# A change to a kernel

A Trainium2 kernel in raw Bass. Each change is traced through the code before it is run; then its result is given, and at the end why.

## The inputs

From the reference program:

~~~python
kernel_name = 'mk_decoder_preln_d2_seqx_r4_bd7a96'
~~~

The reference program's inputs, by name, type and shape:

~~~text
x: float32 [16, 256, 256]
ctx_1024: float32 [16, 77, 256]
mask_Bx1xSxS2_ff0: float32 [16, 1, 256, 77]
mask_SxS2_ik0: int32 [256, 77]
L0_attn_Wq: float32 [256, 256]
L0_attn_Wk: float32 [256, 256]
L0_attn_Wv: float32 [256, 256]
L0_attn_Wo: float32 [256, 256]
L0_attn_bo: float32 [256]
L0_xattn_wq: float32 [256, 16, 16]
L0_xattn_wk: float32 [256, 16, 16]
L0_xattn_wv: float32 [256, 16, 16]
L0_xattn_wo: float32 [16, 16, 256]
L0_ffn_gate_w: float32 [16, 256]
L0_ffn_w1: float32 [16, 256, 512]
L0_ffn_w2: float32 [16, 512, 256]
L1_attn_Wq: float32 [512, 256]
L1_attn_Wkv_down: float32 [64, 256]
L1_attn_Wk_up: float32 [512, 64]
L1_attn_Wv_up: float32 [512, 64]
L1_attn_Wo: float32 [256, 512]
L1_xattn_Wq: float32 [256, 256]
L1_xattn_bq: float32 [256]
L1_xattn_Wk: float32 [256, 256]
L1_xattn_bk: float32 [256]
L1_xattn_Wv: float32 [256, 256]
L1_xattn_bv: float32 [256]
L1_xattn_Wo: float32 [256, 256]
L1_xattn_bo: float32 [256]
L1_ffn_w_gate: float32 [768, 256]
L1_ffn_w_up: float32 [768, 256]
L1_ffn_w_down: float32 [256, 768]
~~~

## The kernel

This version passes the check below. Parts that the changes do not touch are left out, as marked.

~~~python
import numpy as np
import concourse.bass as bass
from concourse import mybir
from collections import namedtuple
from contextlib import ExitStack
F32 = mybir.dt.float32
BF16 = mybir.dt.bfloat16
I32 = mybir.dt.int32
U32 = mybir.dt.uint32
I16 = mybir.dt.int16
U16 = mybir.dt.uint16
ALU = mybir.AluOpType
# ... lines 13 to 18 left out
T = 512
NT = T // 128
NB = T // S
NG = B * S // T
E, TOPK = 16, 2
CAP = int(1.25 * B * S * TOPK / E)
SLOTS = E * CAP
# ... lines 26 to 50 left out
class Norm:
    def __init__(self, nc, ctx, tag):
        sb = lambda name, shape: ctx.enter_context(nc.sbuf_tensor(f"{tag}_{name}", shape, F32))
# ... lines 54 to 63 left out
        before = NT * n if before is None else before
# ... lines 65 to 81 left out
    def tensor(self, p, q, n, banks, ident, before=None):
        before = NT * n if before is None else before
        for j in range(NT):
            p.wait_ge(q.ln_h, before + j + 1)
            for c in range(2):
                t = p.transpose(banks[c][:, 128 * j:128 * j + 128], self.h[:, j, 128 * c:128 * c + 128], ident)
# ... lines 88 to 128 left out
def layer0(nc, ctx, c, io, dr):
    st = ExitStack()
    with st:
        def sb(name, shape, dt=F32):
            return st.enter_context(nc.sbuf_tensor("a_" + name, shape, dt))
        P = c.banks
        ident = c.ident[:, :]
# ... lines 136 to 141 left out
        wg = sb("wg", [128, 2, E])
# ... lines 143 to 147 left out
        before = sb("before", [128, 128], BF16)
        ones = sb("ones", [128, 128], BF16)
        eid = sb("eid", [128, E])
        carry = sb("carry", [128, E])
# ... lines 152 to 163 left out
        h2 = [sb(f"h2_{k}", [128, NT, D]) for k in range(2)]
        hT0 = early[7].rearrange("p (u t) -> p u t", u=2)
        hT1 = sb("hT1", [128, 2, T])
        hT2 = hT1
        ex = [w[:, :, :].rearrange("p c n -> p (c n)")[:, 1024:1024 + T] for w in (c.wuT, c.wgT)]
        pk = early[4].rearrange("p (u t) -> p u t", u=2)
        pkm = [[c.expert_x[:, 1024 * (2 * k + e):1024 * (2 * k + e) + 1024].rearrange("p (u t) -> p u t", u=2) for e in range(2)] for k in range(2)]
        pq = [c.expert_w[2][:, 1024 * k:1024 * k + 1024].rearrange("p (u t) -> p u t", u=2) for k in range(2)]
        pkt = c.wuT[:, :, :].rearrange("p c n -> p (c n)")[:, 0:NB * 2 * 128].rearrange("p (b u n) -> p b u n", b=NB, u=2)
        vpad = [c.expert_w[k].rearrange("p (j h d) -> p j h d", j=NT, h=H) for k in range(2)]
        state = [early[2 + k].rearrange("p (b u h d) -> p b u h d", b=NB, u=2, h=8) for k in range(2)]
        A = c.hT_all[:, 0, 0:2048].rearrange("p (r e k t) -> p r e k t", r=RG, e=2, k=2)
        oT = sb("oT", [128, 4, T])
        rden = sb("rden", [128, NT, H])
        at = c.wgT[:, :, :].rearrange("p c n -> p (c n)")[:, 0:NT * D].rearrange("p (j n) -> p j n", j=NT)
        aT = c.wdT[:, :, :].rearrange("p f n -> p (f n)")[:, 0:2 * T].rearrange("p (u t) -> p u t", u=2)
        ctxT = sb("ctxT", [128, 2, NB, S2])
        amask = [sb(f"amask_{k}", [128, NT, S2]) for k in range(2)]
        xqT = sb("xqT", [128, 2, T])
        xkm = [sb(f"xkm_{k}", [128, 2, NB, 2, S2]) for k in range(2)]
        xvpad = [sb(f"xvpad_{k}", [S2, NB, H, 32]) for k in range(2)]
        L = [sb(f"L_{k}", [128, H, S2]) for k in range(2)]
        Lm = [sb(f"Lm_{k}", [128, H]) for k in range(2)]
        PT = sb("PT", [S2, H, S])
        oxT = oT
        zeros = h2[1][:, :, :].rearrange("p j n -> p (j n)")
        NZ = SLOTS // 512
        xrden = sb("xrden", [128, NT, H])
        xat, axT = at, aT
        later = c.later
        ctx_w = {n: c.expert_x[:, 2048 + 512 * k:2048 + 512 * k + 512].rearrange("p (c n) -> p c n", n=D) for k, n in enumerate(("Wq", "Wk", "Wv", "Wo"))}
        ctx_x = [c.expert_x[:, 308 * k:308 * k + 308].rearrange("p (u b k) -> p u b k", u=2, b=NB) for k in range(NEARLY)]
# ... lines 196 to 202 stand in the diff
        topf = sb("topf", [128, NT, TOPK])
        oh = sb("oh", [128, TOPK, NT, E])
        M = sb("M", [128, NT + 1, E], BF16)
        rank = sb("rank", [128, NT, E])
        pick = sb("pick", [128, TOPK, NT, E])
        r = sb("r", [128, TOPK, NT])
        valid = sb("valid", [128, TOPK, NT])
        slot = sb("slot", [128, TOPK, NT])
        drop = sb("drop", [128, TOPK, NT])
        slot_s = sb("slot_s", [128, TOPK, NT], I32)
        slot_g = sb("slot_g", [128, TOPK, NT], I32)
        prob = sb("prob", [128, TOPK, NT])
        psum2 = sb("psum2", [128, NT])
        wt = sb("wt", [128, TOPK, NT])
        q = signals(nc, st, "a_w a_pool a_dve xin_in xr_in ctx_in mask_in x2_stored stored zeroed "
                            "st0 st1 st2 mo0 mo1 mo2 ve0 ve1 ve2 rs0 rs1 rs2 sh0 sh1 sh2 h0 h1 h2 "
                            "front_made front_kept feat_ready km_ready xb_ready den_ready xden_ready "
                            "Lm_ready sub_ready exp_ready lg_ready top_ready topi_ready router kept_m eneg slots_ready "
                            "made0 made1 made2 made3 kept0 kept1 kept2 kept3 l_in l_made l_kept l_out_kept")
        stat_s, mom_s, var_s, rstd_s, h_s = ((q.st0, q.st1, q.st2), (q.mo0, q.mo1, q.mo2), (q.ve0, q.ve1, q.ve2),
                                             (q.rs0, q.rs1, q.rs2), (q.h0, q.h1, q.h2))
        shift_s = (q.sh0, q.sh1, q.sh2)
        made, kept = (q.made0, q.made1, q.made2, q.made3), (q.kept0, q.kept1, q.kept2, q.kept3)
        scattered = c.scattered
        x_rows = io["x"].rearrange("(i j p) n -> i p j n", p=128, j=NT)
        y_rows = dr["x_a"].rearrange("(i j p) n -> i p j n", p=128, j=NT)
        ctx_cols = io["ctxT"].rearrange("(i b) (c p) k -> i c p b k", b=NB, p=128)
        mask_rows = io["mask_Bx1xSxS2_ff0"].rearrange("(i j p) k -> i p j k", p=128, j=NT)
        slot_rows = dr["slots_in"].rearrange("(a p r) n -> a p (r n)", p=128, r=4)
        FIRST, LAST = -2 * NS + 2, (NG + 4) * NS + 2
        def group_step(t):
            return t // NS, t % NS
        def there(i):
            return 0 <= i < NG
        def turned(j):
            return tuple(f"xt{j}_{n}" for n in range(RG))
        UNITS = {0: (("xtok0", -3), ("xtok1", -3), ("k0", 1), ("k1", 1), ("tok2", -1), ("tok3", -1), ("xq1", -2)),
# ... lines 240 to 247 stand in the diff
        place, used, front, turn_of = {}, [0, 0, 0, 0], {}, 0
        for t in range(FIRST, LAST):
            g, s = group_step(t)
            if s % 2 == 0 and there(g):
                front["lin", g, s // 2] = len(front)
            if s % 2 and there(g - 2):
                front["x", g - 2, s // 2] = len(front)
            for name, ahead in UNITS[s]:
                if there(g + ahead):
                    k = turn_of % 4
                    place[name, g + ahead] = (k, used[k])
                    used[k] += 1
                    turn_of += 1
        def bank(name, i):
            return P[4 + place[name, i][0]]
        def room(e, name, i):
            k, n = place[name, i]
            if n:
                e.wait_ge(kept[k], n)
        def full(name, i):
            return made[place[name, i][0]]
        def wait_full(e, name, i):
            k, n = place[name, i]
            e.wait_ge(made[k], n + 1)
        def freed(name, i):
            return kept[place[name, i][0]]
        def wait_kept(e, name, i):
            k, n = place[name, i]
            e.wait_ge(kept[k], n + 1)
        def position(h):
            return 4 * (h % 8 // 2) + 2 * (h // 8) + h % 2
        LATER = {79: "xk0", 80: "xv0 xk1", 82: "xv1", 83: "xm0", 84: "vo0", 85: "xm1 vo1", 86: "xk2 xv2", 87: "xk3",
# ... lines 280 to 291 left out
        weights = ((wk, io["L0_attn_Wk"]), (wq, io["L0_attn_Wq"]), (wv, io["L0_attn_Wv"]),
                   (wo, io["L0_attn_Wo"]), (xwq, io["L0_xattn_wq"]), (xwk, io["L0_xattn_wk"]),
                   (xwv, io["L0_xattn_wv"]), (xwo, io["L0_xattn_wo"]), (wg, io["L0_ffn_gate_w"]))
        NLOAD = len(weights) + 1
        NDVE, NROUTER, NPOOL = 7, 20, 23
        with nc.Block() as block:
            @block.sync
            def _(s):
# ... lines 300 to 316 left out
                for t in range(FIRST, LAST):
# ... lines 318 to 335 left out
                    if k == 6 and there(g - 3):
                        wait_kept(s, "xproj0", g - 3)
                        wait_kept(s, "xproj1", g - 3)
# ... lines 339 to 366 left out
            def _(g_):
# ... lines 368 to 373 left out
                p.iota(eid[:, :], [[1, E]], base=0, channel_multiplier=0, allow_small_or_imprecise_dtypes=True).then_inc(q.a_pool, 1)
# ... lines 375 to 449 left out
            def _(p):
# ... lines 451 to 453 left out
                def scores(i, w):
                    b, u = w // 2, w % 2
                    f = front["lin", i, w]
                    if w == 0:
                        p.wait_ge(q.km_ready, 4 * i + 4)
                        wait_kept(p, "q0", i)
                        wait_kept(p, "q1", i)
# ... lines 461 to 485 left out
                def values(i, w):
# ... lines 487 to 491 left out
                    room(p, name, i)
# ... lines 493 to 502 left out
                    x.then_inc(full(name, i), 1)
                def turn_norm(n, i, h):
                    for u, half in enumerate("ab"):
                        name = f"turn{n}{half}"
                        room(p, name, i)
                        for j in range(NT):
                            p.wait_ge(h_s[n], NT * i + j + 1)
                            x = p.transpose(bank(name, i)[:, 128 * j:128 * j + 128], h[:, j, 128 * u:128 * u + 128], ident)
                        x.then_inc(full(name, i), 1)
                def columns(name, i, w, src, m):
                    room(p, name, i)
                    for u in range(2):
                        x = p.matmul(bank(name, i)[:, :], w[:, u, 128 * m:128 * m + 128], src[:, u, :], start=(u == 0), stop=(u == 1))
                    x.then_inc(full(name, i), 1)
                def v_rows(i, a):
                    name = f"v{a}"
                    room(p, name, i)
# ... lines 520 to 523 left out
                    x.then_inc(full(name, i), 1)
                def key_rows(i):
                    wait_kept(p, "k0", i)
                    wait_kept(p, "k1", i)
                    room(p, "pkt", i)
                    for b in range(NB):
                        for u in range(2):
                            x = p.transpose(bank("pkt", i)[:, 128 * (2 * b + u):128 * (2 * b + u) + 128], pk[:, u, S * b:S * b + 128], ident)
                    x.then_inc(full("pkt", i), 1)
                def states(i, b):
# ... lines 534 to 536 left out
                    room(p, name, i)
# ... lines 538 to 540 left out
                    x.then_inc(full(name, i), 1)
                def to_tokens(name, i, src, j):
                    room(p, name, i)
                    for u in range(4):
                        x = p.transpose(bank(name, i)[:, 128 * u:128 * u + 128], src[:, u, 128 * j:128 * j + 128], ident)
                    x.then_inc(full(name, i), 1)
                def to_columns(name, i, src, b):
                    room(p, name, i)
                    for j in (2 * b, 2 * b + 1):
                        for u in range(2):
                            x = p.transpose(bank(name, i)[:, S * u + 128 * (j % 2):S * u + 128 * (j % 2) + 128], src[:, j, 128 * u:128 * u + 128], ident)
                    x.then_inc(full(name, i), 1)
                def project(name, i, src, w, b):
                    room(p, name, i)
# ... lines 555 to 558 left out
                    x.then_inc(full(name, i), 1)
                def x_keys(i):
                    p.wait_ge(q.ctx_in, 32 * (i + 1))
                    room(p, "xk", i)
                    for m in range(2):
                        for u in range(2):
                            x = p.matmul(bank("xk", i)[:, KX * m:KX * m + KX], xwk[:, u, 128 * m:128 * m + 128],
                                         ctxT[:, u, :, :].rearrange("p b k -> p (b k)"), start=(u == 0), stop=(u == 1))
                    x.then_inc(full("xk", i), 1)
                def x_rows_v(i):
                    room(p, "xv", i)
                    for b in range(NB):
                        for u in range(2):
                            x = p.matmul(bank("xv", i)[0:S2, D * b:D * b + D], ctxT[:, u, b, :], xwv[:, u, :], start=(u == 0), stop=(u == 1))
                    x.then_inc(full("xv", i), 1)
                def x_turn(i, j):
                    n = NT * i + j
                    p.wait_ge(q.exp_ready, n + 1)
                    for rg in range(RG):
                        name = f"xt{j}_{rg}"
                        room(p, name, i)
                        for k in range(4):
                            x = p.transpose(bank(name, i)[0:S2, 128 * k:128 * k + 128], L[n % 2][:, 4 * rg + k, :], ident)
                        x.then_inc(full(name, i), 1)
                def x_values(i, b):
                    for j in (2 * b, 2 * b + 1):
                        for rg in range(RG):
                            wait_kept(p, f"xt{j}_{rg}", i)
                    wait_kept(p, "xv", i)
                    for half, tag in enumerate("ab"):
                        name = f"xval{b}{tag}"
                        room(p, name, i)
                        for k in range(2):
                            for hh in range(4):
                                h = 8 * half + 4 * k + hh
                                x = p.matmul(bank(name, i)[32 * hh:32 * hh + 32, S * k:S * k + S], xvpad[i % 2][:, b, h, :], PT[:, position(h), :],
                                             start=True, stop=True, tile_position=(0, 32 * hh))
                        x.then_inc(full(name, i), 1)
# ... lines 597 to 611 stand in the diff
                    B_ = later_bank(name, j)
                    if n == 0:
                        p.wait_ge(q.l_in, 16 * (11 + 2 * NEARLY))
                        p.wait_ge(q.front_kept, 4 * front["x", NG - 1, NT - 1] + 4)
                    if n >= 4:
                        wait_later_kept(p, later_units[n - 4][:2], int(later_units[n - 4][2:]))
                    if name == "xk":
                        x = context_columns(p, B_, ctx_w["Wk"], ctx_x[j])
                    elif name == "xv":
                        x = context_columns(p, B_, ctx_w["Wv"], ctx_x[j])
                    elif name == "xm":
                        wait_later_kept(p, "xk", j)
                        x = context_scores(p, B_, ctx_w["Wq"], c.second["bq"], kbT[j % 2])
                    else:
                        wait_later_kept(p, "xv", j)
                        x = context_outputs(p, B_, ctx_w["Wo"], vbT[j % 2])
                    x.then_inc(q.l_made, 1)
                def ranks(i):
                    p.wait_ge(q.kept_m, i + 1)
                    room(p, "rank", i)
                    B_ = bank("rank", i)
                    p.matmul(B_[:, 0:NT * E + E], before[:, :], M[:, :, :], start=True, stop=False, skip_group_check=True)
                    for k in range(1, NT + 1):
                        x = p.matmul(B_[:, E * k:E * (NT + 1)], ones[:, :], M[:, 0:NT + 1 - k, :], start=False, stop=(k == NT),
                                     skip_group_check=True)
                    x.then_inc(full("rank", i), 1)
                for t in range(FIRST, LAST):
                    g, s = group_step(t)
                    now, back1, back2, back3, back4 = (there(g - n) for n in range(5))
                    ahead1, ahead2 = there(g + 1), there(g + 2)
                    if s % 2 == 0 and now:
                        scores(g, s // 2)
# ... lines 644 to 647 left out
                    if s == 0:
# ... lines 649 to 660 left out
                        if back1:
                            wait_kept(p, "val2", g - 1)
# ... lines 663 to 692 left out
                    if s == 3:
# ... lines 694 to 696 left out
                            wait_kept(p, "xval1a", g - 3)
                            wait_kept(p, "xval1b", g - 3)
                            to_tokens("xtok2", g - 3, oxT, 2)
                            to_tokens("xtok3", g - 3, oxT, 3)
                        if back4:
                            turn_norm(2, g - 4, h2[(g - 4) % 2])
                        if back1:
                            x_rows_v(g - 1)
                    if s == 4:
                        if now:
                            wait_kept(p, "val0", g)
                            wait_kept(p, "val1", g)
                            to_tokens("tok0", g, oT, 0)
                            to_tokens("tok1", g, oT, 1)
                        if ahead1:
                            columns("q0", g + 1, wq, hT0, 0)
                            columns("q1", g + 1, wq, hT0, 1)
                        if back3:
                            wait_kept(p, "xtok2", g - 3)
                            wait_kept(p, "xtok3", g - 3)
                            to_columns("xcol1", g - 3, xat, 1)
                        if back4:
                            logits(g - 4)
                    if s == 5:
                        if back2:
                            x_turn(g - 2, 1)
                        if now:
                            wait_kept(p, "tok0", g)
                            wait_kept(p, "tok1", g)
                            to_columns("col0", g, at, 0)
                        if back3:
                            wait_kept(p, "xcol1", g - 3)
# ... lines 729 to 736 stand in the diff
                            project("proj0", g, aT, wo, 0)
                        if back1:
                            turn_norm(1, g - 1, h1)
                        if back2:
                            x_values(g - 2, 0)
                        if ahead2:
                            turn_norm(0, g + 2, h0)
                        if back4:
                            ranks(g - 4)
                        if ahead1:
                            states(g + 1, 0)
                            states(g + 1, 1)
                    if s == 7:
                        if back2:
                            x_turn(g - 2, 2)
                        if back1:
                            wait_kept(p, "turn1a", g - 1)
                            wait_kept(p, "turn1b", g - 1)
                            columns("xq0", g - 1, xwq, hT1, 0)
                    for name, j in later_at(t):
                        context_unit(name, j)
            @block.scalar
            def _(a):
                a.activation(rden[:, 0, 0:1], ident[:, 0:1], ACT.Exp)
                a.wait_ge(q.a_dve, NDVE)
                def keep(name, i, out, src, **how):
                    wait_full(a, name, i)
                    a.activation(out, src, ACT.Copy, **how).then_inc(freed(name, i), 1)
                def keep_norm(n, i, out):
                    for u, half in enumerate("ab"):
                        keep(f"turn{n}{half}", i, out[:, u, :], bank(f"turn{n}{half}", i)[:, :])
                def features(name, i, m, last):
# ... lines 769 to 779 left out
                def keep_x_values(i, b):
                    for half, tag in enumerate("ab"):
                        name = f"xval{b}{tag}"
                        keep(name, i, oxT[:, 2 * half:2 * half + 2, S * b:S * b + S], bank(name, i)[:, :].rearrange("p (c t) -> p c t", c=2))
                def keep_columns(name, i, out, b):
                    keep(name, i, out[:, :, S * b:S * b + S], bank(name, i)[:, :].rearrange("p (c t) -> p c t", c=2))
# ... lines 786 to 809 left out
                def by_key(i, j):
                    for rg in range(RG):
                        name = f"xt{j}_{rg}"
                        keep(name, i, PT[:, 4 * rg:4 * rg + 4, 128 * (j % 2):128 * (j % 2) + 128], bank(name, i)[0:S2, :].rearrange("p (h t) -> p h t", h=4))
# ... lines 814 to 823 left out
                for t in range(FIRST, LAST):
                    g, s = group_step(t)
                    now, back1, back2, back3, back4 = (there(g - n) for n in range(5))
# ... lines 827 to 833 left out
                    if s == 0:
                        if ahead1:
                            features("k0", g + 1, 0, ("q0", g))
                            features("k1", g + 1, 1, ("q1", g))
                        if back2:
                            keep("xq1", g - 2, xqT[:, 1, :], bank("xq1", g - 2)[:, :], scale=HD ** -0.5)
                        if back3:
                            exponents(g - 3, 3)
                        if back4:
                            normalise(2, g - 4, h2[(g - 4) % 2], x2)
                    if s == 1:
                        if back3:
                            by_key(g - 3, 3)
                        if back1:
                            keep_columns("col1", g - 1, aT, 1)
                        if back3:
                            keep_columns("xcol0", g - 3, axT, 0)
                        if back1:
                            keep_x_keys(g - 1)
                        if ahead1:
                            keep_v(g + 1, 0)
                    if s == 2:
                        if back3:
                            keep_x_values(g - 3, 1)
                        if ahead1:
                            keep("pkt", g + 1, pkt[:, :, :, :].rearrange("p b u n -> p (b u n)"), bank("pkt", g + 1)[:, :])
                        if back2:
                            exponents(g - 2, 0)
                    if s == 3:
                        if back2:
                            by_key(g - 2, 0)
                        if back4:
                            keep_norm(2, g - 4, hT2)
                        if back1:
                            keep_x_v(g - 1)
                    if s == 4:
                        if ahead2:
                            normalise(0, g + 2, h0, xin)
                        if ahead1:
                            features("q0", g + 1, 0, ("k0", g + 1))
                            features("q1", g + 1, 1, ("k1", g + 1))
                        if back3:
# ... lines 876 to 883 stand in the diff
                        if now:
                            keep_columns("col0", g, aT, 0)
                        if ahead1:
                            keep_v(g + 1, 1)
                    if s == 6:
                        if back1:
                            keep_norm(1, g - 1, hT1)
                        if back2:
                            keep_x_values(g - 2, 0)
                        if ahead2:
                            keep_norm(0, g + 2, hT0)
                        if back2:
                            exponents(g - 2, 2)
                        if back4:
                            a.wait_ge(q.top_ready, NT * (g - 3))
                            a.activation(prob[:, :, :], top[:, :, 0:TOPK].rearrange("p j k -> p k j"), ACT.Exp, scale=-1.0).then_inc(q.eneg, 1)
                    if s == 7:
                        if back2:
                            by_key(g - 2, 2)
                        if back1:
                            keep("xq0", g - 1, xqT[:, 0, :], bank("xq0", g - 1)[:, :], scale=HD ** -0.5)
                    for name, j in later_at(t):
                        if name in ("xk", "xv"):
                            wait_later_made(a, name, j)
                            keep_context(a, (kbT if name == "xk" else vbT)[j % 2], later_bank(name, j), c.second["b" + name[1]]).then_inc(q.l_kept, 1)
                        elif name == "xm":
                            wait_later_made(a, name, j)
                            a.activation(later.scores_row[j], later_bank(name, j)[:, 0:3 * KX], ACT.Copy).then_inc(q.l_kept, 1)
            @block.vector
            def _(v):
                v.memset(vpad[0][:, :, :, :], 0.0).then_inc(q.a_dve, 1)
# ... lines 915 to 991 left out
                def choose(i):
                    wait_full(v, "gate", i)
                    v.tensor_copy(lg[:, :, :], bank("gate", i)[:, 0:NT * E].rearrange("p (j e) -> p j e", e=E)).then_inc(freed("gate", i), 1)
                    wait_kept(v, "gate", i)
                    if i:
                        v.wait_ge(q.eneg, i)
                    for j in range(NT):
                        v.max(top[:, j, :], lg[:, j, :]).then_inc(q.top_ready, 1)
                    v.wait_ge(q.top_ready, NT * (i + 1))
                    for j in range(NT):
                        v.max_index(topi[:, j, :], top[:, j, :], lg[:, j, :]).then_inc(q.topi_ready, 1)
                    v.wait_ge(q.topi_ready, NT * (i + 1))
                    step = router_steps(i, 0)
                    step(v.tensor_copy(topf[:, :, :], topi[:, :, 0:TOPK]))
                    for k in range(TOPK):
                        v.tensor_tensor(oh[:, k, :, :], bcast(eid[:, :], 1, NT), bcast(topf[:, :, k], 2, E), ALU.is_equal).then_inc(q.router, 1)
                    v.wait_ge(q.router, NROUTER * i + 3)
                    if i:
                        wait_full(v, "rank", i - 1)
                    v.tensor_tensor(M[:, 0:NT, :], oh[:, 0, :, :], oh[:, 1, :, :], ALU.add).then_inc(q.kept_m, 1)
                def count_ranks(i):
# ... lines 1013 to 1015 left out
                    step(v.tensor_tensor(rank[:, :, :], B_[:, 0:NT * E].rearrange("p (j e) -> p j e", e=E), bcast(carry[:, :], 1, NT), ALU.add))
                    v.tensor_tensor(carry[:, :], B_[:, NT * E:NT * E + E], carry[:, :], ALU.add).then_inc(freed("rank", i), 1)
# ... lines 1018 to 1042 left out
                for t in range(FIRST, LAST):
                    g, s = group_step(t)
                    now, back1, back2, back3, back4 = (there(g - n) for n in range(5))
# ... lines 1046 to 1058 left out
                            divide("tok2", g - 1, 2, rden, q.den_ready, at)
                            divide("tok3", g - 1, 3, rden, q.den_ready, at)
                    if s == 2:
                        if back1:
                            add_stream("proj1", g - 1, 1, x1[(g - 1) % 3], xr)
                        if back3:
                            if g >= 4:
                                v.wait_ge(q.x2_stored, 16 * (g - 3))
                                v.wait_ge(h_s[2], NT * (g - 3))
                            add_stream("xproj0", g - 3, 0, x2, x1[(g - 3) % 3])
                        if ahead2:
                            v.wait_ge(q.xin_in, 16 * (g + 3))
                            moments(0, g + 2, xin)
                    if s == 3:
                        if back1:
                            wait_kept(v, "proj0", g - 1)
                            wait_kept(v, "proj1", g - 1)
                            moments(1, g - 1, x1[(g - 1) % 3])
                        if back3:
                            divide("xtok2", g - 3, 2, xrden, q.xden_ready, xat)
                            divide("xtok3", g - 3, 3, xrden, q.xden_ready, xat)
                        if ahead2:
                            shifts(0, g + 2)
                    if s == 4:
                        if now:
                            divide("tok0", g, 0, rden, q.den_ready, at)
                            divide("tok1", g, 1, rden, q.den_ready, at)
                        if ahead1:
                            for m in range(2):
                                if g + 1 >= 2 and m == 0:
                                    wait_full(v, "val3", g - 1)
                                positive(f"q{m}", g + 1, m, pq[(g + 1) % 2][:, m, :])
# ... lines 1091 to 1100 stand in the diff
                            add_stream("proj0", g, 0, x1[g % 3], xr)
                        if back3:
                            wait_kept(v, "xproj0", g - 3)
                            wait_kept(v, "xproj1", g - 3)
                            moments(2, g - 3, x2)
                        if back4:
                            count_ranks(g - 4)
                        if ahead1:
                            keep_state(g + 1, 0)
                            keep_state(g + 1, 1)
                    if s == 7:
                        if back3:
                            shifts(2, g - 3)
                        if back4:
                            weigh(g - 4)
                    for name, j in later_at(t):
                        if name == "vo":
                            wait_later_made(v, name, j)
                            v.tensor_tensor(later.vo[j], later_bank(name, j)[0:S2, :].rearrange("p (b n) -> p b n", b=NB),
                                            bcast(ctx_bo[0:S2, :], 1, NB), ALU.add).then_inc(q.l_out_kept, 1)
        clear(nc, q)
def share(nc, ctx, c):
    room = ctx.enter_context(nc.sbuf_tensor("shared", [128, 10240], F32))
    c.expert_w = [room[:, 2048 * k:2048 * k + 2048] for k in range(3)]
    c.expert_x = room[:, 6144:10240]
    c.arrived = signals(nc, ctx, "ew0 ew1 ew2 ex0 ex1 ex2 first0 first1 first2 first3 first4")
    c.first = (c.arrived.first0, c.arrived.first1, c.arrived.first2, c.arrived.first3, c.arrived.first4)
    def part(at, shape, dt=F32):
        n = int(np.prod(shape))
        v = c.expert_x[:, at:at + n]
        v = v if dt == F32 else v.bitcast(dt)
        return v.rearrange("p (a b) -> p a b", a=shape[0])
# ... lines 1133 to 1148 left out
    rows = [c.hT_all[:, 0, T * i:T * i + 3 * KX] for i in range(NG)]
    c.later = namedtuple("Later", "scores_row xm row vo")(
        rows, [r[:, 0:2 * KX].rearrange("p (c b k) -> p c b k", c=2, b=NB) for r in rows],
        [r[:, 2 * KX:3 * KX].rearrange("p (b k) -> p b k", b=NB) for r in rows],
        [c.hT_all[0:S2, 1, T * i:T * i + T].rearrange("p (b n) -> p b n", b=NB) for i in range(NG)])
# ... lines 1154 to 1195 left out
def experts(nc, ctx, c, io, dr):
    st = ExitStack()
    with st:
        def sb(name, shape, dt=F32):
            return st.enter_context(nc.sbuf_tensor("b_" + name, shape, dt))
        P = c.banks
        ident = c.ident[:, :]
# ... lines 1203 to 1222 left out
        with nc.Block() as block:
            @block.sync
            def _(s):
# ... lines 1226 to 1228 left out
                for e in range(E):
                    if e + 3 < E:
                        s.wait_ge(q.xT_psum, RT * (e + 1))
                        load_slots(s, c, dr, e + 3)
                    if e < E - 1:
                        s.wait_ge(q.y_ready, RT * (e + 1))
                        s.dma_start(out_rows[e], Y[e % 2][:, :, :]).then_inc(left[e % 2], 16)
                    if e + 3 < E:
                        load_expert(s, c, io, e + 3)
                    if e == E - 3:
                        load_second_projections(s, c, io)
                    if e == E - 2:
                        s.wait_ge(q.xT_psum, RT * E)
# ... lines 1242 to 1245 left out
                for j in range(RT):
                    s.wait_ge(q.y_ready, RT * (E - 1) + j + 1)
                    s.dma_start(out_rows[E - 1][:, j, :], Y[(E - 1) % 2][:, j, :]).then_inc(left[(E - 1) % 2], 16)
                s.wait_ge(left[0], 16 * (E // 2))
                s.wait_ge(left[1], 16 * (E // 2 - 1 + RT))
            @block.tensor
            def _(p):
                def by_width(e, j):
# ... lines 1254 to 1261 left out
                    for u in range(2):
                        t = p.transpose(P[n % 2][:, 128 * u:128 * u + 128], X[k][:, j, 128 * u:128 * u + 128], ident)
# ... lines 1264 to 1287 left out
                def weight_turned(k, part):
# ... lines 1289 to 1295 left out
                    for n in range(4 * part, 4 * part + 4):
                        col, r = n // nr, n % nr
                        t = p.transpose(P[7][:, 128 * (n % 4):128 * (n % 4) + 128],
                                        w[:, 128 * (ncol * r + col):128 * (ncol * r + col) + 128], ident)
# ... lines 1300 to 1302 left out
                for e in range(E):
                    for n in range(HN):
                        hidden(e, n)
                        if e + 1 < E and n in (1, 3, 4, 5, 6):
# ... lines 1307 to 1312 left out
            def _(a):
                for e in range(E):
# ... lines 1315 to 1323 left out
            def _(v):
# ... lines 1325 to 1355 left out
                for e in range(E):
                    for j in range(RT):
                        if e + 1 < E:
# ... lines 1359 to 1367 left out
def layer1(nc, ctx, c, io, dr):
    st = ExitStack()
    with st:
        def sb(name, shape, dt=F32):
            return st.enter_context(nc.sbuf_tensor("c_" + name, shape, dt))
        P = c.banks
        ident = c.ident[:, :]
# ... lines 1375 to 1385 left out
        keep = sb("keep", [128, NB, S2])
# ... lines 1387 to 1399 left out
        hT0 = sb("hT0", [128, 2, T])
        hT = sb("hT", [128, 2, T])
        latT = [sb(f"latT_{k}", [128, T]) for k in range(2)]
        lat = [sb(f"lat_{k}", [128, NT, LR]) for k in range(2)]
        qT = [sb(f"qT_{k}", [128, NP, T]) for k in range(2)]
# ... lines 1405 to 1419 left out
        xPT = sb("xPT", [S2, T])
# ... lines 1421 to 1438 left out
        UNITS = {0: (("xturn", -2, 1), ("q3", 0, 1), ("xout0", -2, 2), ("xout1", -2, 2)),
# ... lines 1440 to 1442 left out
                 4: (("turn2a", -2, 1), ("turn2b", -2, 1), ("latk", 1, 1), ("q0", 1, 1)),
                 5: (("q1", 1, 1), ("turn1a", -1, 1), ("turn1b", -1, 1)),
# ... lines 1445 to 1457 left out
        after = {name: n for units in UNITS.values() for name, _, n in units}
        def bank(name, i):
            return P[5 + place[name, i][0]]
        def room(e, name, i):
            k, _, n = place[name, i]
            if n:
                e.wait_ge(kept[k], n)
        def full(name, i):
            return made[place[name, i][0]]
# ... lines 1467 to 1471 left out
        def wait_kept(e, name, i, parts=None):
            k, _, n = place[name, i]
            e.wait_ge(kept[k], n + (parts or after[name]))
        NLOAD = NSECOND
        with nc.Block() as block:
# ... lines 1477 to 1525 left out
            def _(p):
# ... lines 1527 to 1567 left out
                def turn(t):
                    for e in range(2):
# ... lines 1570 to 1572 left out
                        for k in range(2):
                            for u in range(2):
                                x = p.transpose(P[2 + e][:, S * k + 128 * u:S * k + 128 * u + 128],
                                                pr[t % 2][:, e, u, 128 * k:128 * k + 128], ident)
# ... lines 1577 to 1589 left out
                def turn_norm(n, i):
                    for u, half in enumerate("ab"):
                        name = f"turn{n}{half}"
                        room(p, name, i)
                        for j in range(NT):
                            p.wait_ge(h_s[n], NT * i + j + 1)
                            x = p.transpose(bank(name, i)[:, 128 * j:128 * j + 128], h[n][:, j, 128 * u:128 * u + 128], ident)
                        x.then_inc(full(name, i), 1)
                def latent(i):
                    wait_kept(p, "turn0a", i)
                    wait_kept(p, "turn0b", i)
                    room(p, "lat", i)
                    for u in range(2):
                        x = p.matmul(bank("lat", i)[:, :], wdn[:, u, :], hT0[:, u, :], start=(u == 0), stop=(u == 1))
                    x.then_inc(full("lat", i), 1)
                def latent_keys(i):
                    wait_kept(p, "lat", i)
                    room(p, "latk", i)
                    for j in range(NT):
                        x = p.transpose(bank("latk", i)[:, LR * j:LR * j + LR], latT[i % 2][0:LR, 128 * j:128 * j + 128], c.ident[0:LR, 0:LR])
                    x.then_inc(full("latk", i), 1)
                def queries(i, m):
                    name = f"q{m}"
                    room(p, name, i)
                    for u in range(2):
                        x = p.matmul(bank(name, i)[:, :], wa[:, u, m, :, :].rearrange("p e r -> p (e r)"), hT0[:, u, :], start=(u == 0), stop=(u == 1))
                    x.then_inc(full(name, i), 1)
                def project(i, b):
                    name = f"project{b}"
                    p.wait_ge(q.aT_ready, NS * i + NP * b + NP)
                    room(p, name, i)
# ... lines 1621 to 1624 left out
                    x.then_inc(full(name, i), 1)
                def x_scores(i):
                    wait_kept(p, "turn1a", i)
                    wait_kept(p, "turn1b", i)
                    room(p, "xs", i)
# ... lines 1630 to 1633 left out
                    x.then_inc(full("xs", i), 1)
                def x_turn(i):
                    p.wait_ge(q.xe_ready, NT * (i + 1))
                    room(p, "xturn", i)
                    for j in range(NT):
                        x = p.transpose(bank("xturn", i)[0:S2, 128 * j:128 * j + 128], L[:, j, :], ident)
                    x.then_inc(full("xturn", i), 1)
                def x_values(i, b):
# ... lines 1642 to 1644 left out
                    room(p, name, i)
# ... lines 1646 to 1648 left out
                    x.then_inc(full(name, i), 1)
# ... lines 1650 to 1688 left out
            def _(a):
# ... lines 1690 to 1743 left out
                for t in range(FIRST, LAST):
# ... lines 1745 to 1758 left out
                    if s == 4 and late:
                        keep_norm(2, g - 2, [c.hT_all[:, u, T * (g - 2):T * (g - 2) + T] for u in range(2)])
                    if s == 5 and ahead:
                        keep_unit("q0", g + 1, qT[(g + 1) % 2][:, 0, :], bank("q0", g + 1)[:, :])
                        keep_unit("q1", g + 1, qT[(g + 1) % 2][:, 1, :], bank("q1", g + 1)[:, :])
# ... lines 1764 to 1776 left out
            def _(v):
                v.memset(c.amax[:, :], 0.0).then_inc(q.c_dve, 1)
                v.wait_ge(sq.c_w, 16 * NLOAD)
                v.tensor_scalar(keep[:, :, :], imask[:, :, :], 0.0, HD ** -0.5, ALU.not_equal, ALU.mult).then_inc(q.c_dve, 1)
                v.wait_ge(q.c_dve, 2)
                v.tensor_scalar(pen[:, :, :], keep[:, :, :], HD ** -0.5, 1e9 * HD ** 0.5, ALU.subtract, ALU.mult).then_inc(q.c_dve, 1)
# ... lines 1783 to 1835 left out
                def penalties(i):
# ... lines 1837 to 1840 left out
                    for b in range(NB):
                        x = v.tensor_tensor(pen2[:, b, :, :], bcast(later.row[i][:, b, :], 1, NB), keep[:, :, :], ALU.mult)
# ... lines 1843 to 1845 left out
                def masked(i):
                    wait_full(v, "xs", i)
                    v.tensor_tensor(L[:, :, :].rearrange("p (b r) k -> p b r k", b=NB),
                                    bank("xs", i)[:, 0:NT * S2].rearrange("p (b r k) -> p b r k", b=NB, r=2),
                                    bcast(keep[:, :, :], 1, NB), ALU.mult).then_inc(freed("xs", i), 1)
# ... lines 1851 to 1923 left out
def feed_forward(nc, ctx, c, io, dr, out):
    st = ExitStack()
    with st:
        def sb(name, shape, dt=F32):
            return st.enter_context(nc.sbuf_tensor("d_" + name, shape, dt))
# ... lines 1929 to 1932 left out
        W = 2 * T
# ... lines 1934 to 1950 left out
        sq = [spare[:, W:W + T].bitcast(U16), sb("sig_int", [128, W], U16)[:, :]]
# ... lines 1952 to 1955 left out
        def pair(ap):
            return ap.rearrange("p (f t) -> p f t", t=T)
# ... lines 1958 to 1960 left out
        def up_tile(n):
# ... lines 1962 to 1966 left out
            return hT[:, :, T * i:T * i + T]
        def tile(n):
            f = n % (FC // 2)
            g = n // (FC // 2)
            return raw[:, 2 * f:2 * f + 2, T * g:T * g + T]
        def kept_until(m):
            return NU + sum(k // 2 not in IN_BANKS for k in range(m + 1))
        of = [pair(up[:, NG * NT * D:NG * NT * D + FC * T]), pair(hT[:, 0, 0:FC * T])]
        oi = [pair(hT[:, 1, FC * T // 2 * k:FC * T // 2 * k + FC * T // 2].bitcast(I16)) for k in range(2)]
        xin = [up[:, NT * D * g:NT * D * g + NT * D].rearrange("p (j n) -> p j n", j=NT) for g in range(NG)]
        PIECES = [(0, 0, 128), (0, 128, 128), (0, 256, 256)] + [(g, 0, T) for g in range(1, NG)]
# ... lines 1978 to 1985 left out
        with nc.Block() as block:
# ... lines 1987 to 2006 left out
            def _(p):
                def product(wT, m, bank):
                    g, f = m // FC, m % FC
                    for u in range(2):
                        t = p.matmul(bank[:, :], wT[:, u, 128 * f:128 * f + 128], hT[:, u, T * g:T * g + T], start=(u == 0), stop=(u == 1))
                    t.then_inc(q.unit_made, 1)
                def turn_max(k):
# ... lines 2014 to 2016 left out
                    p.transpose(scale_bank[k][0:1, 0:128], top[k][:, :], c.ident[:, :]).then_inc(q.max_turned, 1)
                def spread_peak(k):
                    n = ORDER.index(k)
                    p.wait_ge(q.peak_made, n + 1)
                    p.matmul(gmx[k], peak[k][:, :].broadcast_to([1, 128]), c.ident[0:1, 0:1], start=True, stop=True).then_inc(q.peak_spread, 1)
# ... lines 2022 to 2054 left out
            def _(a):
# ... lines 2056 to 2069 left out
                for m in range(NU):
                    a.wait_ge(q.unit_made, m + 1)
                    a.activation(raw[:, m % FC, T * (m // FC):T * (m // FC) + T], P[m % 8][:, :], ACT.Copy).then_inc(q.unit_kept, 1)
# ... lines 2073 to 2090 left out
                for n in range(NTILE):
                    if n >= NI:
                        a.wait_ge(q.prod_ready, n - NI + 1)
                    if n in IN_BANKS:
                        for m in (2 * n, 2 * n + 1):
                            x = a.activation(u_room[n % NI][:, T * (m % 2):T * (m % 2) + T], unit_bank(m)[:, :], ACT.Copy, scale=inv["u"][:, :])
# ... lines 2097 to 2104 left out
                for n, (g, at, width) in enumerate(PIECES):
                    if g >= 2:
                        a.wait_ge(q.of_ready, n - 1)
                    a.activation(oi[g % 2][:, :, at:at + width], raw[:, :, T * g + at:T * g + at + width], ACT.Copy, scale=inv["o"][:, :]).then_inc(q.oi_ready, 1)
            @block.vector
            def _(v):
# ... lines 2111 to 2135 left out
                def quantise_input(g):
                    cols = hT[:, :, T * g:T * g + T]
# ... lines 2138 to 2230 left out
def program(nc, io, dr, out):
    ctx = ExitStack()
    with ctx:
# ... lines 2234 to 2237 left out
        c.ident = ctx.enter_context(nc.sbuf_tensor("ident", [128, 128], F32))
        with ExitStack() as once:
            q = signals(nc, once, "ident_made")
            with nc.Block() as block:
                @block.gpsimd
                def _(g):
                    g.memset(c.ident[:, :], 0.0).then_inc(q.ident_made, 1)
                    g.wait_ge(q.ident_made, 1)
                    g.affine_select(out=c.ident[:, :], in_=c.ident[:, :], pattern=[[-1, 128]], base=0, channel_multiplier=1,
# ... lines 2247 to 2259 left out
def kernel(**inputs):
# ... lines 2261 to 2270 left out
    for k in ("L0_attn_Wq", "L0_attn_Wk", "L0_attn_Wv", "L0_attn_Wo", "L0_ffn_gate_w",
              "L1_attn_Wkv_down", "L1_attn_Wo", "L1_xattn_Wq"):
        lay[k] = t[k].T
# ... lines 2274 to 2291 left out
~~~

## The check

Each version is built for the chip and then run in the instruction-level simulator with its race detector on. The run must end, and the outputs must be finite and agree with the reference within bounds. A version can fail by a data race, a semaphore race, a deadlock, NaN or inf, wrong values, a read of memory that it has not written, or a refusal by the build. The simulator fills memory that was never written with NaN and refuses most reads of bytes that still belong to an earlier tile.

## Change 1, to the kernel above

~~~diff
--- before.py
+++ after.py
@@ -196,7 +196,6 @@
         ctx_bo = wv[:, 0, :]
         spare = c.wuT[:, :, :].rearrange("p c n -> p (c n)")
         kbT, vbT = ([spare[:, 616 * n + 308 * k:616 * n + 308 * k + 308].rearrange("p (u b k) -> p u b k", u=2, b=NB) for k in range(2)] for n in range(2))
-        lgT = sb("lgT", [E, T])
         lg = sb("lg", [128, NT, E])
         top = sb("top", [128, NT, 8])
         topi = sb("topi", [128, NT, 8], U32)
@@ -240,8 +239,8 @@
                  1: (("val0", 0),) + tuple((n, -3) for n in turned(3)) + (("col1", -1), ("xcol0", -3), ("xk", -1), ("v0", 1)),
                  2: (("proj1", -1), ("xproj0", -3), ("xval1a", -3), ("xval1b", -3), ("pkt", 1)),
                  3: (("val1", 0),) + tuple((n, -2) for n in turned(0)) + (("xtok2", -3), ("xtok3", -3), ("turn2a", -4), ("turn2b", -4), ("xv", -1)),
-                 4: (("tok0", 0), ("tok1", 0), ("q0", 1), ("q1", 1), ("xcol1", -3), ("logits", -4)),
-                 5: (("val2", 0),) + tuple((n, -2) for n in turned(1)) + (("col0", 0), ("xproj1", -3), ("v1", 1), ("gate", -4)),
+                 4: (("tok0", 0), ("tok1", 0), ("q0", 1), ("q1", 1), ("xcol1", -3), ("gate", -4)),
+                 5: (("val2", 0),) + tuple((n, -2) for n in turned(1)) + (("col0", 0), ("xproj1", -3), ("v1", 1)),
                  6: (("proj0", 0), ("turn1a", -1), ("turn1b", -1), ("xval0a", -2), ("xval0b", -2), ("turn0a", 2), ("turn0b", 2),
                      ("rank", -4), ("state0", 1), ("state1", 1)),
                  7: (("val3", 0),) + tuple((n, -2) for n in turned(2)) + (("xq0", -1),)}
@@ -597,15 +596,10 @@
                 def logits(i):
                     wait_kept(p, "turn2a", i)
                     wait_kept(p, "turn2b", i)
-                    room(p, "logits", i)
-                    for u in range(2):
-                        x = p.matmul(bank("logits", i)[0:E, :], wg[:, u, :], hT2[:, u, :], start=(u == 0), stop=(u == 1))
-                    x.then_inc(full("logits", i), 1)
-                def gate(i):
-                    wait_kept(p, "logits", i)
                     room(p, "gate", i)
                     for j in range(NT):
-                        x = p.transpose(bank("gate", i)[:, E * j:E * j + E], lgT[:, 128 * j:128 * j + 128], c.ident[0:E, 0:E])
+                        for u in range(2):
+                            x = p.matmul(bank("gate", i)[:, E * j:E * j + E], hT2[:, u, 128 * j:128 * j + 128], wg[:, u, :], start=(u == 0), stop=(u == 1))
                     x.then_inc(full("gate", i), 1)
                 def context_unit(name, j):
                     n = later_units.index(f"{name}{j}")
@@ -729,8 +723,6 @@
                             project("xproj1", g - 3, axT, xwo, 1)
                         if ahead1:
                             v_rows(g + 1, 1)
-                        if back4:
-                            gate(g - 4)
                     if s == 6:
                         if now:
                             wait_kept(p, "col0", g)
@@ -876,8 +868,6 @@
                             keep_columns("xcol1", g - 3, axT, 1)
                         if back2:
                             exponents(g - 2, 1)
-                        if back4:
-                            keep("logits", g - 4, lgT[:, :], bank("logits", g - 4)[0:E, :])
                     if s == 5:
                         if back2:
                             by_key(g - 2, 1)
@@ -1091,10 +1081,10 @@
                         if back1:
                             shifts(1, g - 1)
                     if s == 5:
+                        if back4:
+                            choose(g - 4)
                         if back3:
                             add_stream("xproj1", g - 3, 1, x2, x1[(g - 3) % 3])
-                        if back4:
-                            choose(g - 4)
                     if s == 6:
                         if now:
                             v.wait_ge(q.xb_ready, NT * (g + 1))
~~~

### Trace

**Step 1. The hunks in order.**
- Hunk 1 removes the SBUF tensor `lgT` ([E, T] fp32); later allocations move down.
- Hunk 2 alters `UNITS`. Step 4 ends with `("gate", -4)` in place of `("logits", -4)`, and step 5 loses `("gate", -4)`. It touches banks P[4..7] and the counts of `made`/`kept`.
- Hunk 3 rewrites `logits(i)`: eight matmuls into the `gate` bank, stationary operand `hT2[:, u, 128j:128j+128]`, moving operand `wg[:, u, :]`. The transposing `gate(i)` goes.
- Hunk 4 removes the PE call `gate(g - 4)` at s == 5.
- Hunk 5 removes the ScalarE `keep("logits", ...)` at s == 4.
- Hunk 6 puts VectorE's `choose(g - 4)` before `add_stream("xproj1", ...)` at s == 5.

**Step 2. Shapes and operands of the new matmul.** The old form gave [16, 512], which was then transposed per 128 columns. The new form computes `lhsT.T @ rhs` with lhsT [128, 128] and rhs [128, 16], so each j gives 128 tokens by 16 experts at columns 16j..16j+15. `choose` reads `bank("gate", i)[:, 0:NT * E]` as `p (j e)`, NT = 4 and 64 columns, all 128 partitions. The layout agrees. Both operands are fp32 in SBUF and the output is fp32 in PSUM, 256 bytes per partition, inside one bank. The u sum covers the same two halves of D, so the values are the same products.

**Step 3. Four accumulation groups in one bank.** Does a start at j = 1 damage j = 0? The order is j0u0 (start), j0u1 (stop), j1u0 (start), and so on. The Trainium skill's PSUM page says a first matmul clears the written bits over the bank, not the data, and hurts only a group still open there. Group j = 0 has had its last addition before j = 1 starts. At j3u1 only columns 48..63 are added to, and their bits were set by j3u0. All 64 columns end with full sums.

**Step 4. Order of units on PE against `UNITS`.** `room` waits for every earlier use of its bank, so a PE order that differs from `UNITS` could lock. PE at s == 4 issues tok0, tok1, q0, q1, xcol1, then `logits(g - 4)`, which is now `gate`. The list reads the same. At s == 5 the printed PE order is `x_turn(g-2, 1)`, col0, xproj1, v1, matching the shortened list; the issue point of `val2` is left out and unaltered. No printed line names `logits` as a unit or `lgT` any more.

**Step 5. Bank partners around gate, steady group.** Give gate index 0: tok0 -5, tok1 -4, q0 -3, q1 -2, xcol1 -1, val2 +1, xt1_0 +2, xt1_1 +3, xt1_2 +4. The gate therefore needs tok1 freed, which VectorE does with `divide("tok1", ...)` at s == 4. It also waits on turn2a and turn2b, kept by ScalarE's `keep_norm(2, g - 4, hT2)` at s == 3. Both precede it.

Now xt1_2 needs gate freed. Formerly ScalarE freed this bank at s == 4; now VectorE frees it in `choose` at s == 5. Can VectorE be stuck before that on something PE issues after xt1_2? With the old VectorE order it would be: `add_stream("xproj1")` comes first, and xproj1 is issued on PE after xt1. Hunk 6 removes that cycle, since `choose` is now the first printed action at s == 5. The lines 1046 to 1058, which may act at odd steps, are left out.

**Step 6. Inside `choose`.** The copy carries `freed("gate", i)` before any other wait except `wait_full(v, "gate", i)`. Then come `wait_kept(v, "gate", i)`, met by that copy, and `q.eneg` >= i. For i = 1 (g = 5), eneg was raised at g = 4, s == 6. For i = 0 the wait is skipped. `wait_full(v, "rank", i - 1)` refers to PE's s == 6 of the group before. None points forward, so `add_stream("xproj1")` is reached.

**Step 7. Units after the removed slot.** Before, proj0 followed gate; now it follows v1. Counting back four: proj0 with xt1_3 (ScalarE `by_key` at s == 5), turn1a with col0 (ScalarE s == 5), turn1b with xproj1 (VectorE s == 5), xval0a with v1 (ScalarE s == 5), xval0b with proj0 (VectorE s == 6, first in the printed list there). Each release lies earlier than, or needs only PE work before, its waiter. From xval0b onward the distances are as they were.

**Step 8. First and last trips.** For g < 4 there is no gate or logits unit, so the assignment is unaltered. At g = 4 the steady count of step 5 holds. At g = NG step 4 holds xcol1 and gate, and step 5 holds xt1_0..3 and xproj1, so xt1_3 pairs with gate; `choose` again frees it. There turn1a pairs with xt1_1, turn1b with xt1_2, xval0a with xt1_3, and xval0b with xproj1, all released at s == 5. At g = NG + 3 only turn2a, turn2b, gate and rank are left; gate pairs with xproj1 of the group before, freed long since.

**Step 9. `hT2` is `hT1`.** The removed ScalarE keep used to prove that PE had read `hT2` before `keep_norm(1, g - 1, hT1)` rewrites it at s == 6. Is the write still ordered? Gate's last matmul raises `made`; VectorE waits on it and raises `kept`; PE's xt1_2 waits on that through `room`; ScalarE's `by_key(g - 2, 1)` waits for xt1_2 before s == 6. At g = NG the same chain runs through xt1_3. Also, `keep_norm(1)` waits for turn1a, a later PE transpose, and the TensorE page states that matmuls complete in program order. The earlier matmuls of the unit are covered by that rule too.

**Step 10. Other edges.** `hT2` is complete before the read: both `wait_kept` lines on turn2a and turn2b stand. `lg` is rewritten by the next copy only after `topi_ready` was awaited in the previous `choose`. The per-bank `made` and `kept` counts stay serial, since each use waits for all earlier frees. `wg` was already an operand of these matmuls; its load wait is in lines left out. `later_bank` is left out, but the first context unit waits on `q.front_kept`.

**Step 11. Weighing.** No fault was found. The riskiest new access is the rewrite of `hT1` over `hT2` without the logits keep. It is closed by `room` on the xt1 unit together with `by_key`, and by the in-order completion of PE. The lock risk of xt1_2 on gate is closed by `choose` standing before `add_stream("xproj1")`. The forecast is a pass, with some doubt left for the unseen VectorE lines.

Verdict before the run: it passes the check (chance of passing: 90 in 100).

### Result

The version passed the check. It also gave the right result on a Trainium2 chip.

## Why change 1 passed

A near version deadlocked:

~~~text
DeadlockException: Deadlock detected!
simulate(): machine quiescent with 47 timeline(s) still parked — deadlock:
  core 0 I-164: parked on SemWait { wait: SyncWait { sync_type: semaphore, id: 172, ant_name: Some("kept3"), wait_mode: sem_ge_imm, wait_value: Some(51), wait_reg: None }, receive_overhead_ns: 0 }
  core 0 I-2751: parked on SemWait { wait: SyncWait { sync_type: semaphore, id: 169, ant_name: Some("kept0"), wait_mode: sem_ge_imm, wait_value: Some(50), wait_reg: None }, receive_overhead_ns: 29 }
[cut]
~~~

From that version to this one:

~~~diff
--- before.py
+++ after.py
@@ -1082,8 +1082,8 @@
                             shifts(1, g - 1)
                     if s == 5:
+                        if back4:
+                            choose(g - 4)
                         if back3:
                             add_stream("xproj1", g - 3, 1, x2, x1[(g - 3) % 3])
-                        if back4:
-                            choose(g - 4)
                     if s == 6:
                         if now:
~~~

The weak point is the early release of the `gate` bank. `UNITS` now ends step 4 with `("gate", -4)`. With all units present, the order from there is `gate`, `val2`, `xt1_0`, `xt1_1`, `xt1_2`, so `xt1_2` takes the same one of four banks, and its `room` waits until `choose` has copied `gate` out. In the kernel before the change the unit there was `logits`, freed by ScalarE's `keep("logits", ...)` at s == 4. `gate` itself came after `xproj1`, so `choose` could safely follow `add_stream("xproj1", ...)`.

The near version differs only in that VectorE order. VectorE would wait in `add_stream` for `xproj1`, PE issues `xproj1` after `xt1_2`, and `xt1_2` waits for the copy in `choose`, which stands behind `add_stream`. That closes a cycle. Its message shows waits parked on `kept3` and `kept0`, which are bank-release semaphores. It names no unit or engine, but the counts can be matched. Counting `UNITS` from `FIRST`, with eight steps a group and at least six groups, the first `gate` (at g = 4) is the 50th use of its bank, so the `room` of the next `xt1_2` waits for `kept0` >= 50, the printed value. The `xproj1` of that step is the 51st use of its bank, so a wait for its release is `kept3` >= 51, the other printed value. The rule comes from the code: a bank's release must not stand in its engine's queue behind work that needs a unit PE issues after the bank's next user.

The values hold because the skill's PSUM page says a first matmul clears a bank's written bits and not its data, and each j group is complete before the next starts.

The trace in hindsight. The forecast was right. Step 5 decided it: `xt1_2` reuses the bank of `gate`, and the old VectorE order would close a cycle. The near version deadlocked with exactly that order. The recounts agree, among them `proj0` with `xt1_3` in the steady group and `gate` with `xt1_3` at g = NG. Steps 5, 7 and 8 use four `xt1` units; `RG` is not printed and follows from `position(h)`, sixteen heads in fours. Step 5 left open lines 1046 to 1058, step 4 the issue point of `val2`, step 10 `later_bank` and the load of `wg`. The pass shows that none of these stops or corrupts the run, and the chip run gave the right result.

To carry over. When a unit in a rotating bank list is moved or its release passes to another engine, find the unit that next takes its bank and check that the releasing engine does not first wait for something issued after that unit.
